# A change to a kernel

A Trainium2 kernel in raw Bass. Each change is traced through the code before it is run; then its result is given, and at the end why.

## The inputs

From the reference program:

~~~python
kernel_name = 'mk_flamingo_gated_d2_seqx_r8_30edf2'
~~~

The reference program's inputs, by name, type and shape:

~~~text
x: float32 [8, 256, 256]
ctx_1024: float32 [8, 64, 128]
g_xattn: float32 [2]
g_ffn: float32 [2]
L0_xattn_Wq: float32 [256, 2048]
L0_xattn_Wk: float32 [128, 2048]
L0_xattn_Wv: float32 [128, 2048]
L0_xattn_Wo: float32 [2048, 256]
L0_xattn_gq: float32 [128]
L0_xattn_gk: float32 [128]
L0_ffn_router_weight: float32 [64, 256]
L0_ffn_e_bias: float32 [64]
L0_ffn_w_gate: float32 [64, 256, 88]
L0_ffn_w_up: float32 [64, 256, 88]
L0_ffn_w_down: float32 [64, 88, 256]
L0_ffn_sh_gate: float32 [256, 88]
L0_ffn_sh_up: float32 [256, 88]
L0_ffn_sh_down: float32 [88, 256]
L1_xattn_Wq: float32 [256, 256]
L1_xattn_bq: float32 [256]
L1_xattn_Wk: float32 [128, 256]
L1_xattn_bk: float32 [256]
L1_xattn_Wv: float32 [128, 256]
L1_xattn_bv: float32 [256]
L1_xattn_Wkv_dca: float32 [128, 512]
L1_xattn_bkv_dca: float32 [512]
L1_xattn_qn_w: float32 [16]
L1_xattn_qn_b: float32 [16]
L1_xattn_kn_w: float32 [16]
L1_xattn_kn_b: float32 [16]
L1_xattn_kn_dca_w: float32 [16]
L1_xattn_kn_dca_b: float32 [16]
L1_xattn_Wo: float32 [256, 256]
L1_xattn_bo: float32 [256]
L1_ffn_gate_weight: float32 [8, 256]
L1_ffn_gate_up_weights: float32 [8, 352, 256]
L1_ffn_down_weights: float32 [8, 256, 176]
L1_ffn_shared_gate_up: float32 [704, 256]
L1_ffn_shared_down: float32 [256, 352]
~~~

## The kernel

This version passes the check below. Parts that the changes do not touch are left out, as marked.

~~~python
from contextlib import ExitStack
import concourse.bass as bass
from concourse import mybir
F32 = mybir.dt.float32
F32R = mybir.dt.float32r
I32 = mybir.dt.int32
ACT = mybir.ActivationFunctionType
ALU = mybir.AluOpType
AX = mybir.AxisListType
P = 128
B, SQ, DIM = 8, 256, 256
SKV, CDIM = 64, 128
# ... lines 13 to 15 left out
NG = NT // G
C = DIM // P
H0, D0 = 16, 128
# ... lines 19 to 25 left out
FC = -(-W1 // P)
# ... lines 27 to 29 left out
class Ring:
    def __init__(self, banks, full, free):
        self.banks, self.full, self.free = banks, full, free
    def end(self):
        return RingEnd(self)
class RingEnd:
    def __init__(self, ring):
        self.ring, self.base, self.even, self.k = ring, 0, 0, 0
    def at(self, before, each=0, i=0):
# ... lines 39 to 41 left out
        pos, bank = self.base + self.k, self.ring.banks[(self.even + self.k) % len(self.ring.banks)]
        self.k += 1
        return pos, bank
    def fill(self, pe):
        pos, bank = self._take()
        if not (isinstance(pos, int) and pos < len(self.ring.banks)):
            pe.wait_ge(self.ring.free, pos - len(self.ring.banks) + 1)
        return bank
    def read(self, eng):
        pos, bank = self._take()
        eng.wait_ge(self.ring.full, pos + 1)
        return bank
    def evacuated(self, eng, back=1):
        eng.wait_ge(self.ring.free, self.base + self.k - back + 1)
# ... lines 56 to 59 left out
        self.eng, self.sem, self.base, self.k = eng, sem, 0, 0
# ... lines 61 to 66 left out
    def wait(self, k=None):
        self.eng.wait_ge(self.sem, self.base + (self.k if k is None else k))
def flamingo(nc, a, out, stages=4):
    with ExitStack() as ctx:
        def sb(name, shape, dt=F32, scope=ctx):
            return scope.enter_context(nc.sbuf_tensor(name, shape, dt))
        def sem(name):
            return ctx.enter_context(nc.semaphore(name))
        bank = [ctx.enter_context(nc.psum_tensor(f"bank{n}", [P, 512], F32)) for n in range(8)]
        q_ring = Ring([bank[0], bank[1]], sem("q_full"), sem("q_free"))
        s_ring = Ring([bank[2], bank[3]], sem("s_full"), sem("s_free"))
# ... lines 78 to 89 left out
        same = ExitStack()
        xnT = sb("xnT", [P, C, G * P], scope=same)
        same.close()
# ... lines 93 to 104 left out
        before = sb("before", [P, 8, 8])
# ... lines 106 to 115 left out
        part = [soft[:, n // 4, (n % 4) * 256:(n % 4 + 1) * 256] for n in range(16)]
        ctx_rows = sb("ctx_rows", [P, CDIM])
        gqk = sb("gqk", [P, 2])
        gscale = sb("gscale", [P, 1])
        first = ExitStack()
        loaded = ExitStack()
        wq = sb("wq", [P, C, H0 * D0], scope=loaded)
        loaded.close()
# ... lines 124 to 139 stand in the diff
        prob = soft[:, 0, :]
        ksb = soft[:, 1:3, :].rearrange("p j (h d) -> p (j h) d", d=D0)
        ksq = attnT[:].rearrange("p b h t -> p (b h) t")
        kstat = sb("kstat", [P, 2, H0], scope=first)
        kT = sb("kT", [P, H0, P], scope=first)
        vw = sb("vw", [P, 2, 8, DIM], scope=first)
        qvar = sb("qvar", [P, G * H0], scope=first)
        rq = sb("rq", [P, G * H0], scope=first)
        first.close()
        rows = ExitStack()
        xw = sb("xw", [P, 2, G, ROW], scope=rows)
        y2_rows = sb("y2_rows", [P, 2, K0 * DIM], scope=rows)
        y2_sum = sb("y2_sum", [P, 2, DIM], scope=rows)
        keyT = sb("keyT", [P, T // 2], scope=rows)
        rows.close()
        gu_hi = sb("gu_hi", [P, 2 * G * ROW + 2 * K0 * DIM + 2 * DIM + T // 2], F32R)[:, 0:C * 5 * 4 * F1].rearrange(
            "p (c e g n) -> p c e g n", c=C, e=5, g=2)
        second = ExitStack()
        sh_g = sb("sh_g", [I0, G * P], scope=second)
        sh_h = sb("sh_h", [I0, G * P], scope=second)
        w_gu = sb("w_gu", [P, 4, 2, C, 2 * I0], scope=second)
        w_dn = sb("w_dn", [I0, 4, 2, DIM], scope=second)
        xg = sb("xg", [P, 4, 2, ROW], scope=second)
        xgT = sb("xgT", [P, 2, 2, C, P], scope=second)
        act_g = sb("act_g", [I0, 2, 2 * P], scope=second)
        act_h = sb("act_h", [I0, 2, 2 * P], scope=second)
        y = sb("y", [P, 4, 2, DIM], scope=second)
        src_now = sb("src_now", [P, 4, 2], I32, scope=second)
        dst_now = sb("dst_now", [P, 4, 2], I32, scope=second)
        second.close()
        loaded = ExitStack()
        gu1 = sb("gu1", [P, C, 5, 2, 2 * F1], scope=loaded)
        loaded.close()
# ... lines 173 to 183 left out
        heads = ExitStack()
        qk1_sq = sb("qk1_sq", [P, QK, D1], scope=heads)
        q1T = sb("q1T", [P, C, G * P], scope=heads)
        heads.close()
# ... lines 188 to 192 left out
        k_blocks = sb("k_blocks", [P, 2, C, 8, SKV])
# ... lines 194 to 196 left out
        ctx1T = sb("ctx1T", [P, 2, 3 * SKV])
# ... lines 198 to 202 left out
        bo1 = sb("bo1", [1, DIM])
        qn = sb("qn", [P, 2, D1])
        kn = sb("kn", [P, 2, D1])
        table = nc.dram_tensor("table", (T + 1, ROW), F32, kind="Internal").ap()
        y2 = nc.dram_tensor("y2", (K0 * T + E0 * CAP, DIM), F32, kind="Internal").ap()
        const_ready = sem("const_ready")
        ident_zero = sem("ident_zero")
        x_loaded = sem("x_loaded")
# ... lines 211 to 217 stand in the diff
        dve_chain = sem("dve_chain")
        wait_done, pe_wait_done, pool_wait_done = sem("wait_done"), sem("pe_wait_done"), sem("pool_wait_done")
        xn_ready = sem("xn_ready")
        kn_ready = sem("kn_ready")
        q2_ready = sem("q2_ready")
        q2_split = sem("q2_split")
        wq_rounded = sem("wq_rounded")
        wq_split = sem("wq_split")
# ... lines 226 to 268 left out
        c1_full = sem("c1_full")
        c1_ready = sem("c1_ready")
        w_rounded = sem("w_rounded")
        w_split = sem("w_split")
        xn_rounded = sem("xn_rounded")
        xn_split = sem("xn_split")
        gate_shifted = sem("gate_shifted")
        gate_exp = sem("gate_exp")
# ... lines 277 to 287 stand in the diff
        Q4, S4, T4 = Q3 + 4 * NQ, S3 + 4 * NQ, T3 + 4 * NQ
        QA, SA, TA = 4, 8, 18
        W3 = 8 + 2 * 6
        TF = 6
        Q5, S5, T5 = Q4 + QA * NG, S4 + SA * NG, T4 + TA * NG
        QM, SM, TM, TMF = 20, 20, 20, 4
        block = ctx.enter_context(nc.Block())
        @block.sync
        def _(sp):
# ... lines 297 to 305 stand in the diff
                           T_PREP + T_STEP * (m - 2) - T_HEADS + 2)
                sp.dma_start(ctx_rows[:], ctx_d[m * P:(m + 1) * P, :]).then_inc(ctx_loaded, 16)
            sp.wait_ge(zero_ready, 1)
            for n in range(NT):
                sp.dma_start(y2[n * P * K0:(n + 1) * P * K0, :].rearrange("(p k) d -> p k d", p=P),
                             zeros[:, 0:DIM].unsqueeze(1).to_broadcast([P, K0, DIM])).then_inc(zeroed, 16)
            sp.dma_start(table[T:T + 1, :], zeros[0:1, 0:ROW]).then_inc(table_stored, 16)
            table_d = table[0:T, :].rearrange("(n p) r -> p n r", p=P)
            with sp.Fori(0, NG) as i:
# ... lines 315 to 321 left out
            for e in done1.values():
# ... lines 323 to 333 left out
            for b0 in (0, SKV):
                sp.dma_start(bkv1[b0:b0 + MAIN, :], a["L1_bkv_main"].partition_broadcast(MAIN)).then_inc(w3_loaded, 16)
                sp.dma_start(bkv1[b0 + MAIN:b0 + SKV, :], a["L1_xattn_bkv_dca"].partition_broadcast(
                    SKV - MAIN)).then_inc(w3_loaded, 16)
                for n, name in enumerate(("w", "b")):
                    sp.dma_start(kn[b0:b0 + MAIN, n, :], a["L1_xattn_kn_" + name].partition_broadcast(MAIN)).then_inc(
                        w3_loaded, 16)
                    sp.dma_start(kn[b0 + MAIN:b0 + SKV, n, :], a["L1_xattn_kn_dca_" + name].partition_broadcast(
                        SKV - MAIN)).then_inc(w3_loaded, 16)
# ... lines 343 to 345 left out
            with sp.Fori(1, NQ) as i:
# ... lines 347 to 361 left out
            def next_context(i):
                sp.wait_ge(t_ring.full, T4 + 1 if i is first_group else T4 + TF + TA * (i - 1) + 1)
# ... lines 364 to 369 left out
            full = (FC - 1) * P
            sp.dma_start(dn1[:, 0:FC - 1, :], a["L1_down"][0:full, :].rearrange("(f p) n -> p f n", p=P)).then_inc(
                w4_loaded, 16)
            sp.dma_start(dn1[0:W1 - full, FC - 1, :], a["L1_down"][full:W1, :]).then_inc(w4_loaded, 16)
            sp.dma_start(gate1[:], a["L1_gateT"].rearrange("(c p) e -> p c e", p=P)).then_inc(w4_loaded, 16)
            with sp.Fori(1, NG - 1) as i:
# ... lines 376 to 382 left out
        def _(pool):
# ... lines 384 to 392 left out
            pool.affine_select(out=before[:], in_=before[:], compare_op=ALU.is_gt, fill=0.0,
                               base=0, pattern=[[1, 8], [-1, 8]], channel_multiplier=0).then_inc(r_const, 1)
            pool.affine_select(out=ident[:], in_=ident[:], compare_op=ALU.not_equal, fill=1.0,
# ... lines 396 to 401 left out
            with pool.Fori(0, NG) as i:
# ... lines 403 to 426 left out
            with pool.Fori(0, NQ - 1) as i:
                experts(i, False)
            experts(NQ - 1, True)
            def combine(i):
                for j in range(G):
                    r, base = y2_rows[:, j % 2], 4 * (G * (i - 2) + j)
                    pool.wait_ge(y2_loaded[j % 2], 16 * (2 * i + j // 2 + 1))
                    for n, half in enumerate((4 * DIM, 2 * DIM, DIM)):
                        pool.tensor_tensor(r[:, 0:half], r[:, 0:half], r[:, half:2 * half],
# ... lines 436 to 451 left out
            def key_blocks(i):
                pool.wait_ge(t_ring.free, T4 + TA * i + (TF - 2 if i is first_group else 0))
                for b in range(2):
                    for c in range(C):
                        pool.tensor_tensor(
                            k_blocks[:, b, c], k1T[:, c, b * SKV:(b + 1) * SKV].unsqueeze(1).to_broadcast([P, 8, SKV]),
                            head_mask[:].unsqueeze(2).to_broadcast([P, 8, SKV]), ALU.mult).then_inc(k_blocks_ready, 1)
# ... lines 459 to 462 left out
            pool.affine_select(out=head_mask[:], in_=head_mask[:], compare_op=ALU.is_ge, fill=0.0, base=0,
                               pattern=[[-D1, 8]], channel_multiplier=1).then_inc(mask_step, 1)
            pool.wait_ge(mask_step, 2)
            pool.affine_select(out=head_mask[:], in_=head_mask[:], compare_op=ALU.is_ge, fill=0.0, base=D1 - 1,
# ... lines 467 to 472 left out
            with pool.Fori(1, NG - 1) as i:
# ... lines 474 to 479 left out
        def _(dve):
            qr = q_ring.end()
# ... lines 482 to 522 left out
                    dve.tensor_scalar(xn[:, j, :], x[:, G * i + j, :], mv[:, j, 0:1], rstd[:, j:j + 1],
                                      ALU.subtract, ALU.mult).then_inc(xn_ready, 1)
            def normed(i, eps):
                row_stats(i)
                row_roots(eps)
                row_apply(i)
            NORMED_CHAIN = 2 * G + 1 + ROOT_CHAIN
            def keys_in():
# ... lines 531 to 540 stand in the diff
                ch.wait()
                ch.add(dve.tensor_reduce(kstat[:, 0, :], ksq[:], AX.X, ALU.add))
                ch.wait()
                ch.add(dve.tensor_scalar(kstat[:, 0, :], kstat[:, 0, :], 1.0 / D0, EPS0, ALU.mult, ALU.add))
                ch.wait()
                inverse_root(kstat[:, 1, :], kstat[:, 0, :], H0)
                dve.tensor_tensor(ksb[:], ksb[:], over_head(kstat[:, 1, :], D0), ALU.mult).then_inc(kn_ready, 1)
            def over(v):
                return v.unsqueeze(2).to_broadcast([P, H0, SKV])
# ... lines 550 to 559 left out
            def softmax_pieces(i, par):
                def tile(j):
                    return raw[:, par, j, :].rearrange("p (h k) -> p h k", h=H0)
# ... lines 563 to 578 left out
                def divide(j, before):
                    if before is not None:
                        dve.wait_ge(t_ring.full, before)
# ... lines 582 to 586 left out
            keys_in()
            dve.wait_ge(gqk_loaded, 32)
            dve.scalar_tensor_tensor(out=gscale[:], in0=gqk[:, 0:1], scalar=float(D0) ** -0.5,
                                     in1=gqk[:, 1:2], op0=ALU.mult, op1=ALU.mult).then_inc(gqk_ready, 1)
            key_norm(1)
# ... lines 592 to 596 left out
            for g in range(4):
                dve.wait_ge(wq_rounded, g + 1)
                w = slice(512 * g, 512 * (g + 1))
                dve.tensor_tensor(wq_lo[:, :, w], wq[:, :, w], wq_hi[:, :, w], ALU.subtract).then_inc(wq_split, 1)
            def step(i, first_, last):
                qr.at(Q_PREP, Q_STEP, i)
                ch.at(PREP_CHAIN + STEP_CHAIN * i - (0 if first_ else SOFT_CHAIN))
                by_norm, maximum, shift, sums, divide = softmax_pieces(i - 1, (i + 1) % 2)
                t0 = T_PREP + T_STEP * i - T_HEADS + (0 if last else 2)
# ... lines 606 to 611 left out
                if not first_:
                    dve.wait_ge(s_ring.free, S_PREP + S_STEP * (i - 1) + 8)
                for h in range(H0):
                    dve.tensor_copy(qT[:, h % 3, :], qr.read(dve)[:]).then_inc(q_ring.free, 1)
# ... lines 616 to 621 left out
                                piece(j)
                    if h == 12 and not last:
                        row_stats(i + 1)
                    if h == 15 and not last:
                        row_roots(EPS0)
                dve.wait_ge(q_norm, 2 * i + 1)
                dve.tensor_copy(n_rows[:], n_bank[0:H0, :]).then_inc(n_copied, 1)
                if not last:
# ... lines 630 to 641 stand in the diff
                assert first_ or last or ch.k == STEP_CHAIN, (ch.k, STEP_CHAIN)
            dve.wait_ge(gates_ready, 1)
            dve.wait_ge(x_rest_loaded, 16)
            step(0, True, False)
            with dve.Fori(1, NG - 1) as i:
                step(i, False, False)
            step(NG - 1, False, True)
            normed(0, EPS0)
            def shared_product(i):
                qr.at(Q2, QR, i)
                for half in range(2):
                    dve.wait_ge(s_ring.free, S2 + SR * i + half + 1)
                    h = slice(half * 2 * P, (half + 1) * 2 * P)
                    dve.tensor_tensor(sh_h[:, h], sh_g[:, h], qr.read(dve)[0:I0, 0:2 * P],
                                      ALU.mult).then_inc(q_ring.free, 1)
            dve.wait_ge(s_ring.free, S_PREP + S_STEP * (NG - 1) + 8)
            by_norm, maximum, shift, sums, divide = softmax_pieces(NG - 1, (NG - 1) % 2)
            T_LAST = T2 - T_HEADS + TRF
# ... lines 660 to 702 left out
            for e in done1.values():
# ... lines 704 to 706 left out
            def route(i, last):
                ch.at(ROUTE_BASE + ROUTE_CHAIN * i)
                dve.wait_ge(t_ring.free, T2 + TRF + TR * i)
# ... lines 710 to 758 left out
                for half in range(2):
                    dve.tensor_tensor(keys2[:, :, half, :], tiles(t1), tiles(sel), ALU.mult).then_inc(key_ready, 1)
# ... lines 761 to 777 left out
            with dve.Fori(0, NG - 1) as i:
# ... lines 779 to 781 left out
            dve.wait_ge(t_ring.free, T2 + TR * NG)
# ... lines 783 to 808 left out
            def experts(i, last):
                qr.at(Q3, 4, i)
                for q in range(4):
                    if not (last and q):
                        stage_source(i + (q + 3) // 4, (q + 3) % 4)
                    dve.wait_ge(s_ring.free, S3 + 4 * i + q + 1)
                    b = qr.read(dve)
                    dve.tensor_tensor(act_h[:, q % 2, :], act_g[:, q % 2, :], b[0:I0, 0:2 * P],
                                      ALU.mult).then_inc(q_ring.free, 1)
# ... lines 818 to 827 left out
            with dve.Fori(1, NQ - 1) as i:
                experts(i, False)
            experts(NQ - 1, True)
            def project_keys(par):
                b = qr.read(dve)[:].rearrange("p (s h d) -> p s h d", s=2, h=H1)
                bias = bkv1[:].rearrange("p (s h d) -> p s h d", s=2, h=H1)
                def values(o, bt, v_):
                    rows = slice(o * SKV, (o + 1) * SKV)
                    return dve.tensor_tensor(
                        v_blocks[rows, par, bt, :, o, :], v_[rows].rearrange("p (q o) d -> p q o d", o=2)[:, :, o, :],
                        bias[rows, 1].rearrange("p (q o) d -> p q o d", o=2)[:, :, o, :], ALU.add)
                for o in range(2):
                    values(o, o, b[:, 1])
                dve.tensor_tensor(qk1[:, G * H1:QK, :], b[:, 0], bias[:, 0], ALU.add).then_inc(q_ring.free, 1)
                b = qr.read(dve)[:, 0:DIM].rearrange("p (h d) -> p h d", h=H1)
                values(0, 1, b)
                values(1, 0, b).then_inc(q_ring.free, 1)
            def project_queries():
                for half in range(2):
                    dve.tensor_tensor(
                        qk1[:, 2 * half * H1:2 * (half + 1) * H1, :].rearrange("p (j h) d -> p j (h d)", j=2),
                        qr.read(dve)[:].rearrange("p (j n) -> p j n", j=2),
                        bq1[:].unsqueeze(1).to_broadcast([P, 2, DIM]), ALU.add).then_inc(q_ring.free, 1)
            def centre(i):
                qr.evacuated(dve)
# ... lines 853 to 876 left out
            SPANS = ((0, MAIN), (MAIN, SKV))
# ... lines 878 to 880 left out
            def soft2_front(i, j):
                dve.wait_ge(s_ring.free, S4 + SA * i + 2 * j + 2)
# ... lines 883 to 910 left out
            def attention(i, norm, last):
                ch.at(ATT_BASE + FRONT_CHAIN + NORMED_CHAIN + ATT_CHAIN * i)
                qr.at(Q4 + QA, QA, i)
# ... lines 914 to 967 left out
            qr.at(Q4)
# ... lines 969 to 994 left out
            with dve.Fori(0, NG - 2) as i:
# ... lines 996 to 1018 left out
            def products(i, j):
                for p in range(5):
                    dve.wait_ge(s_ring.free, S5 + SM * i + 5 * j + p + 1)
                    b = qr.read(dve)
# ... lines 1023 to 1028 left out
                    ins.then_inc(q_ring.free, 1)
            def mixture(i, last):
                ch.at(MIX_BASE + MIX_CHAIN * i)
                qr.at(Q5, QM, i)
# ... lines 1033 to 1057 left out
            with dve.Fori(0, NG - 1) as i:
# ... lines 1059 to 1062 left out
        def _(act):
            sr, tr, qr = s_ring.end(), t_ring.end(), q_ring.end()
            act.dma_start(gates[:, 0:2], a["g_xattn"].partition_broadcast(P)).then_inc(gates_loaded, 16)
            act.dma_start(gates[:, 2:4], a["g_ffn"].partition_broadcast(P)).then_inc(gates_loaded, 16)
# ... lines 1067 to 1072 left out
            def context_in(par):
                act.activation(ctxK[:], tr.read(act)[:, 0:P], ACT.Copy).then_inc(t_ring.free, 1)
                b = tr.read(act)
                act.activation(ctxV[:, par, 0:P], b[:, 0:P], ACT.Copy)
                act.activation(ctxV[:, par, P:P + SKV], b[:, 0:SKV], ACT.Copy).then_inc(t_ring.free, 1)
            def keys_in():
                for g in range(4):
                    act.activation(kT[:, 4 * g:4 * g + 4, :], tr.read(act)[:].rearrange(
                        "p (h k) -> p h k", h=4), ACT.Copy, scale=gscale[:]).then_inc(t_ring.free, 1)
            def values_in():
                for p in range(8):
                    b = sr.read(act)
                    lo = vw[0:SKV, :, p, :]
                    act.activation(lo, b[0:SKV, :].rearrange("p (b n) -> p b n", b=2), ACT.Copy)
                    act.activation(vw[SKV:P, 0, p, :], b[SKV:P, DIM:2 * DIM], ACT.Copy)
                    act.activation(vw[SKV:P, 1, p, :], b[SKV:P, 0:DIM], ACT.Copy).then_inc(s_ring.free, 1)
            def exponential(i, j, par):
                act.wait_ge(shifted, G * i + j + 1)
                v = raw[:, par, j, :]
                act.activation(v, v, ACT.Exp).then_inc(exp_done, 1)
            def attn_out(j):
                for g in range(2):
                    act.activation(attnT[:, j % 2, 4 * g:4 * g + 4, :], tr.read(act)[:].rearrange(
                        "p (h t) -> p h t", h=4), ACT.Copy).then_inc(t_ring.free, 1)
            def tokens_in():
                for c in range(C):
                    b = tr.read(act)
# ... lines 1100 to 1115 stand in the diff
                tr.at(T_PREP - (0 if first_ else T_HEADS), T_STEP, i)
                if not last:
                    context_in((i + 1) % 2)
                def scores_out(pair):
                    b = sr.read(act)
                    act.activation(raw[:, i % 2, :, 2 * pair * SKV:2 * (pair + 1) * SKV],
                                   b[:].rearrange("p (j n) -> p j n", j=G), ACT.Copy).then_inc(s_ring.free, 1)
                exps, outs = {2: 0, 3: 1, 8: 2, 12: 3}, {5: 0, 8: 1, 12: 2, 15: 3}
                for h in range(H0):
                    qr.skip(1)
                    qr.evacuated(act)
# ... lines 1127 to 1137 left out
                values_in()
                if not last:
                    tokens_in()
                    keys_in()
            step(0, True, False)
            with act.Fori(1, NG - 1) as i:
                step(i, False, False)
            step(NG - 1, False, True)
            def route_front(i):
                sr.at(S2, SR, i)
                for c in range(C):
                    act.activation(xnT[:, c, :], tr.read(act)[:], ACT.Copy).then_inc(t_ring.free, 1)
                act.wait_ge(table_stored, 16 * i if i is not first_group else 16)
                act.activation(xw[:, i % 2, :, 0:DIM], xn[:], ACT.Copy)
                act.activation(sigs[:, i % 2, :], tr.read(act)[:, 0:G * E0], ACT.Sigmoid).then_inc(t_ring.free, 1)
                if i is not first_group:
                    act.wait_ge(q_ring.free, Q2 + QR * i)
                for half in range(2):
                    act.activation(sh_g[:, half * 2 * P:(half + 1) * 2 * P], sr.read(act)[0:I0, 0:2 * P],
                                   ACT.Silu).then_inc(s_ring.free, 1)
            first_group = 0
            exponential(NG - 1, 0, (NG - 1) % 2)
            tr.at(T2 - T_HEADS)
# ... lines 1161 to 1166 left out
            for e in done1.values():
                act.wait_ge(e, 1)
            def route(i, half, last):
                tr.at(T2 + TRF, TR, i)
                if not last:
                    route_front(i + 1)
                rows = slice(half * E0, (half + 1) * E0)
                act.activation(keyT[rows, bass.ds(G * P * (i - half * (NG // 2)), G * P)], tr.read(act)[rows, :],
                               ACT.Copy).then_inc(t_ring.free, 1)
            with act.Fori(0, NG // 2) as i:
                route(i, 0, False)
            with act.Fori(NG // 2, NG - 1) as i:
                route(i, 1, False)
            route(NG - 1, 1, True)
            tr.at(T2 + TR * NG)
            act.activation(slotsT[:], tr.read(act)[:, 0:E0], ACT.Copy).then_inc(t_ring.free, 1)
            def transposed(q):
                act.activation(xgT[:, q % 2], tr.read(act)[:].rearrange(
                    "p (e c t) -> p e c t", e=2, c=C), ACT.Copy).then_inc(t_ring.free, 1)
            def experts(i, last):
                tr.at(T3 + 1, 4, i)
                sr.at(S3, 4, i)
                for q in range(4):
                    act.activation(act_g[:, q % 2, :], sr.read(act)[0:I0, 0:2 * P],
                                   ACT.Silu).then_inc(s_ring.free, 1)
# ... lines 1192 to 1195 left out
            with act.Fori(0, NQ - 1) as i:
                experts(i, False)
            experts(NQ - 1, True)
            def front(i):
                b = tr.read(act)
                for kind, (lo, hi) in enumerate(((0, MAIN), (MAIN, SKV))):
                    dst = ctx1T[:, kind, :].rearrange("p (b k) -> p b k", b=3)
                    src = b[:, 0:P].rearrange("p (b k) -> p b k", b=2)
                    act.activation(dst[:, 0:2, lo:hi], src[:, :, lo:hi], ACT.Copy)
                    ins = act.activation(dst[:, 2, lo:hi], src[:, 0, lo:hi], ACT.Copy)
                ins.then_inc(t_ring.free, 1)
                for c in range(C):
                    act.activation(xnT[:, c, :], tr.read(act)[:], ACT.Copy).then_inc(t_ring.free, 1)
# ... lines 1209 to 1211 left out
            def keys1_in():
                act.activation(k1T[:], tr.read(act)[:, 0:C * P].rearrange("p (c t) -> p c t", c=C),
                               ACT.Copy).then_inc(t_ring.free, 1)
            def queries1_in():
                for c in range(C):
                    act.activation(q1T[:, c, :], tr.read(act)[:], ACT.Copy).then_inc(t_ring.free, 1)
            def scores_in(i):
                for j in range(G):
                    for c in range(C):
                        act.activation(soft[:, j, c * 512:(c + 1) * 512], sr.read(act)[:], ACT.Copy,
                                       scale=float(D1) ** -0.5).then_inc(s_ring.free, 1)
            def mixture_front():
                for c in range(C):
                    b = tr.read(act)
                    act.activation(xnT_hi[:, c, :], b[:], ACT.Copy)
                    act.activation(xnT[:, c, :], b[:], ACT.Copy).then_inc(t_ring.free, 1)
                act.drain().then_inc(xn_rounded, 1)
                for half in range(2):
                    act.activation(logits[:, half * 2 * E1:(half + 1) * 2 * E1], tr.read(act)[:, 0:2 * E1],
                                   ACT.Copy).then_inc(t_ring.free, 1)
# ... lines 1232 to 1234 left out
            def attention(i, last):
                sr.at(S4 + SA, SA, i)
# ... lines 1237 to 1242 left out
                def attn_out(j):
                    for g in range(2):
                        act.activation(attnT[:, j % 2, 4 * g:4 * g + 4, :], tr.read(act)[:].rearrange(
                            "p (h t) -> p h t", h=4), ACT.Copy).then_inc(t_ring.free, 1)
                def context_out(j):
                    act.activation(c1T[:, j % 2], tr.read(act)[:, 0:DIM].rearrange("p (c t) -> p c t", c=C),
                                   ACT.Copy).then_inc(t_ring.free, 1)
                def round_weights(p):
                    act.activation(gu_hi[:, :, p], gu1[:, :, p], ACT.Copy).then_inc(w_rounded, 1)
# ... lines 1252 to 1284 left out
            sr.at(S4)
# ... lines 1286 to 1291 left out
            with act.Fori(0, NG - 1) as i:
                attention(i, False)
            attention(NG - 1, True)
            def mixture(i, last):
                sr.at(S5, SM, i)
                tr.at(T5 + TMF, TM, i)
                def silu(j):
                    for p in range(5):
                        b = sr.read(act)
                        act.wait_ge(q_ring.free, Q5 + QM * i + 5 * j + p - 1)
                        act.activation(sg[:, (j + p) % 2, :], b[:, 0:2 * F1], ACT.Silu).then_inc(s_ring.free, 1)
                def act_out(j):
                    for g in range(4):
                        n = min(4, FC - 4 * g)
                        act.activation(attn_flat[:, 4 * g:4 * g + n, :], tr.read(act)[:, 0:n * P].rearrange(
                            "p (f t) -> p f t", f=n), ACT.Copy).then_inc(t_ring.free, 1)
# ... lines 1308 to 1321 left out
            with act.Fori(0, NG - 1) as i:
# ... lines 1323 to 1325 left out
        def _(pe):
            qr, sr, tr = q_ring.end(), s_ring.end(), t_ring.end()
            def context_in(m):
                pe.wait_ge(ctx_loaded, 16 * (m + 1))
                for _ in range(2):
                    pe.transpose(tr.fill(pe)[:, 0:P], ctx_rows[:], ident[:]).then_inc(t_ring.full, 1)
            def keys():
                for g in range(4):
                    pe.matmul(qr.fill(pe)[:], ctxK[:], wk[:, 512 * g:512 * (g + 1)],
                              start=True, stop=True).then_inc(q_ring.full, 1)
            def transpose_keys(m):
                pe.wait_ge(kn_ready, m + 1)
                for g in range(4):
                    b = tr.fill(pe)
# ... lines 1340 to 1361 stand in the diff
                for c in range(C):
                    b = tr.fill(pe)
                    for j in range(G):
                        mm = pe.transpose(b[:, j * P:(j + 1) * P], xn[:, j, c * P:(c + 1) * P], ident[:])
                    mm.then_inc(t_ring.full, 1)
                tr.evacuated(pe)
            pe.wait_ge(const_ready, 2)
            context_in(0)
            tr.evacuated(pe)
# ... lines 1371 to 1377 stand in the diff
                    b = tr.fill(pe)
                    for k in range(4):
                        at = (4 * g + k) * P
                        mm = pe.transpose(b[:, k * P:(k + 1) * P], prob[:, at:at + P], ident[:])
                    mm.then_inc(t_ring.full, 1)
            def output(i, j):
                tr.evacuated(pe)
                pe.wait_ge(o_read, G * i + j + 2)
# ... lines 1386 to 1389 left out
            def step(i, first_, last):
                qr.at(Q_PREP, Q_STEP, i)
                sr.at(S_PREP, S_STEP, i)
                tr.at(T_PREP - (0 if first_ else T_HEADS), T_STEP, i)
# ... lines 1394 to 1397 left out
                def scores(h, done):
                    qr.evacuated(pe, done - h)
                    pe.wait_ge(q2_split, H0 * i + h + 1)
                    place = [(h ^ 1) if j >= 2 else h for j in range(G)]
                    for half in range(2):
                        at, row = slice(half * 2 * P, (half + 1) * 2 * P), place[2 * half]
                        for n, v in enumerate((q2_hi, q2_lo)):
                            mm = pe.matmul(n_bank[0:H0, at], band_r[:, H0 - 1 - row:2 * H0 - 1 - row],
                                           v[:, h % 3, at], start=(h == half == n == 0),
                                           stop=(h == H0 - 1 and half == n == 1))
                    if h == H0 - 1:
                        mm.then_inc(q_norm, 1)
                    if h % 2 == 0:
                        s_bank[0] = sr.fill(pe)
                    for j in range(G):
                        at = (2 * j + place[j] % 2) * SKV
                        mm = pe.matmul(s_bank[0][:, at:at + SKV], qT[:, h % 3, j * P:(j + 1) * P],
                                       kT[:, h, (j // 2) * SKV:(j // 2 + 1) * SKV], start=True, stop=True)
                    if h % 2:
                        mm.then_inc(s_ring.full, 1)
                turns, outs = {5: 0, 8: 1, 12: 2, 15: 3}, {6: 0, 9: 1, 13: 2}
                for h in range(H0):
                    b = qr.fill(pe)
# ... lines 1421 to 1424 left out
                    for n, (w, v, c) in enumerate(terms):
                        mm = pe.matmul(b[:], w[:, c, h * D0:(h + 1) * D0], v[:, c, :],
                                       start=(n == 0), stop=(n == len(terms) - 1))
                    mm.then_inc(q_ring.full, 1)
# ... lines 1429 to 1439 left out
                    keys()
                pe.wait_ge(n_copied, i + 1)
                pe.sem_inc(pe_wait_done, 1)
                for j in range(G):
                    mm = pe.transpose(n_bank[:, j * H0:(j + 1) * H0], n_rows[:, j * P:(j + 1) * P],
                                      ident[0:H0, 0:H0])
                mm.then_inc(q_norm, 1)
                values(i % 2)
# ... lines 1448 to 1457 stand in the diff
                qr.at(Q2, QR, i)
                sr.at(S2, SR, i)
                transpose_xn(NG + i)
                b = tr.fill(pe)
                for j in range(G):
                    for c in range(C):
                        mm = pe.matmul(b[:, j * E0:(j + 1) * E0], xnT[:, c, j * P:(j + 1) * P], rwT[:, c, :],
                                       start=(c == 0), stop=(c == C - 1))
                mm.then_inc(t_ring.full, 1)
                for half in range(2):
                    for ring, end, o in ((s_ring, sr, 0), (q_ring, qr, I0)):
                        b = end.fill(pe)
                        for c in range(C):
                            mm = pe.matmul(b[0:I0, 0:2 * P], sh_gu[:, c, o:o + I0],
                                           xnT[:, c, half * 2 * P:(half + 1) * 2 * P], start=(c == 0),
                                           stop=(c == C - 1))
                        mm.then_inc(ring.full, 1)
            pe.wait_ge(r_loaded, 64)
            tr.at(T2 - T_HEADS)
# ... lines 1477 to 1481 left out
            def route(i, last):
                tr.at(T2 + TRF, TR, i)
                if not last:
                    route_front(i + 1)
                pe.wait_ge(q_ring.free, Q2 + QR * (i + 1))
# ... lines 1487 to 1491 left out
                b = tr.fill(pe)
# ... lines 1493 to 1495 left out
                mm.then_inc(t_ring.full, 1)
            with pe.Fori(0, NG - 1) as i:
                route(i, False)
            route(NG - 1, True)
            tr.at(T2 + TR * NG)
            pe.wait_ge(slots_ready, 1)
            pe.transpose(tr.fill(pe)[:, 0:E0], slots[:], ident[0:E0, 0:E0]).then_inc(t_ring.full, 1)
            def transpose_rows(i, q):
                pe.wait_ge(xg_loaded[q], 32 * (i + 1))
                b = tr.fill(pe)
# ... lines 1506 to 1509 left out
                mm.then_inc(t_ring.full, 1)
            def experts(i, last):
                qr.at(Q3, 4, i)
                sr.at(S3, 4, i)
                tr.at(T3 + 1, 4, i)
                for q in range(4):
                    pe.wait_ge(w_loaded[q], 32 * (i + 1))
                    tr.evacuated(pe)
                    for ring, end, o in ((s_ring, sr, 0), (q_ring, qr, I0)):
                        b = end.fill(pe)
# ... lines 1520 to 1523 left out
                        mm.then_inc(ring.full, 1)
                    if not (last and q == 3):
                        transpose_rows(i + (q + 1) // 4, (q + 1) % 4)
                    qr.evacuated(pe)
# ... lines 1528 to 1540 left out
            with pe.Fori(1, NQ - 1) as i:
# ... lines 1542 to 1544 left out
            def front(i):
                pe.wait_ge(ctx_loaded, 16 * (NG + i + 1))
                pe.transpose(tr.fill(pe)[:, 0:P], ctx_rows[:], ident[:]).then_inc(t_ring.full, 1)
                if i is not first_group:
                    transpose_xn(2 * NG + i)
                else:
                    tr.evacuated(pe)
                for swapped in range(2):
                    b = qr.fill(pe)[:, 0:DIM] if swapped else qr.fill(pe)[:]
                    for kind in range(2):
                        w = wkv1[:, kind, :]
                        mm = pe.matmul(b, ctx1T[:, kind, swapped * SKV:swapped * SKV + P],
                                       w[:, DIM:2 * DIM] if swapped else w, start=(kind == 0), stop=(kind == 1))
                    mm.then_inc(q_ring.full, 1)
                if i is first_group:
                    transpose_xn(2 * NG + i)
            def project_queries():
                for half in range(2):
                    b = qr.fill(pe)
                    for k in range(2):
                        j = 2 * half + k
# ... lines 1566 to 1568 left out
                    mm.then_inc(q_ring.full, 1)
            def keys1(i):
                pe.wait_ge(k1_ready, i + 1)
                b = tr.fill(pe)
# ... lines 1573 to 1576 left out
                mm.then_inc(t_ring.full, 1)
            def queries1(i):
                pe.wait_ge(q1_ready, i + 1)
                for c in range(C):
                    b = tr.fill(pe)
# ... lines 1582 to 1585 left out
                    mm.then_inc(t_ring.full, 1)
            def scores1(i):
                pe.wait_ge(t_ring.free, T4 + TF + TA * i)
                pe.wait_ge(k_blocks_ready, 4 * (i + 1))
                for j in range(G):
                    for c in range(C):
                        pe.matmul(sr.fill(pe)[:], q1T[:, c, j * P:(j + 1) * P],
                                  k_blocks[:, j // 2, c].rearrange("p h k -> p (h k)"), start=True,
                                  stop=True).then_inc(s_ring.full, 1)
            def mixture_front(i):
                transpose_xn(3 * NG + i)
                for half in range(2):
                    b = tr.fill(pe)
                    for k in range(2):
                        j = 2 * half + k
# ... lines 1601 to 1603 left out
                    mm.then_inc(t_ring.full, 1)
            def attention(i, last):
                qr.at(Q4 + QA, QA, i)
                sr.at(S4 + SA, SA, i)
# ... lines 1608 to 1614 left out
                def transpose_attn(j):
                    pe.wait_ge(attn_ready, NT + 2 * (G * i + j) + 2)
                    for g in range(2):
                        b = tr.fill(pe)
# ... lines 1619 to 1621 left out
                        mm.then_inc(t_ring.full, 1)
                    place["a", j] = tr.k
                def contexts(j):
                    tr.evacuated(pe, tr.k - place["a", j] + 1)
# ... lines 1626 to 1631 left out
                def transpose_context(j):
                    pe.wait_ge(c1_ready, G * i + j + 1)
                    b = tr.fill(pe)
                    for c in range(C):
                        mm = pe.transpose(b[:, c * P:(c + 1) * P], c1[:, j % 2, c * P:(c + 1) * P], ident[:])
                    mm.then_inc(t_ring.full, 1)
                    place["c", j] = tr.k
                def output(j):
                    tr.evacuated(pe, tr.k - place["c", j] + 1)
# ... lines 1641 to 1669 left out
            qr.at(Q4)
            sr.at(S4)
# ... lines 1672 to 1677 left out
            with pe.Fori(0, NG - 1) as i:
                attention(i, False)
            attention(NG - 1, True)
            def mixture(i, last):
                qr.at(Q5, QM, i)
                sr.at(S5, SM, i)
                tr.at(T5 + TMF, TM, i)
                def gates_ups(j):
                    for p in range(5):
                        for o, (ring, end) in enumerate(((s_ring, sr), (q_ring, qr))):
                            b = end.fill(pe)
# ... lines 1689 to 1693 left out
                            mm.then_inc(ring.full, 1)
                def down(j):
                    pe.wait_ge(q_ring.free, Q5 + QM * i + 5 * (j + 1))
                    for g in range(4):
                        b = tr.fill(pe)
# ... lines 1699 to 1702 left out
                        mm.then_inc(t_ring.full, 1)
                    pe.wait_ge(o_read, G * (3 * NG + i) + j + 1)
                    for f in range(FC):
                        n = min(P, W1 - f * P)
                        if f % 4 == 0:
                            tr.evacuated(pe, 4 - f // 4)
# ... lines 1709 to 1716 left out
                down(1)
                gates_ups(3)
                if not last:
                    mixture_front(i + 1)
                down(2)
                down(3)
            attn_flat = attnT[:].rearrange("p b f t -> p (b f) t")
            pe.wait_ge(w_split, 5)
# ... lines 1725 to 1731 stand in the diff
        "L1_xattn_kn_b", "L1_xattn_kn_dca_w", "L1_xattn_kn_dca_b", "L1_xattn_Wo", "L1_xattn_bo"]
def kernel(**inputs):
    import numpy as np
    import concourse.bacc as bacc
    from concourse.bass_utils import run_bass_kernel_spmd as run
# ... lines 1737 to 1742 stand in the diff
    gu = np.asarray(inputs["L1_ffn_gate_up_weights"]).reshape(E1, 2, F1, DIM)
    shared = np.asarray(inputs["L1_ffn_shared_gate_up"]).reshape(2, 2, F1, DIM).transpose(1, 0, 2, 3)
    gu = np.concatenate([gu, shared], axis=0).reshape(5, 2, 2, F1, DIM)
    laid_out["L1_gu"] = gu.transpose(4, 0, 2, 1, 3).reshape(DIM, 5, 2, 2 * F1)
    down = np.asarray(inputs["L1_ffn_down_weights"]).transpose(0, 2, 1).reshape(E1 * F1, DIM)
    laid_out["L1_down"] = np.concatenate([down, np.asarray(inputs["L1_ffn_shared_down"]).T], axis=0)
    for name, parts in (("L1_kv_main", ("L1_xattn_Wk", "L1_xattn_Wv")), ("L1_bkv_main", ("L1_xattn_bk", "L1_xattn_bv"))):
        kv = np.concatenate([np.asarray(inputs[p]) for p in parts], axis=-1)
        laid_out[name] = kv.reshape(-1, H1, 2, D1).transpose(0, 2, 1, 3).reshape(kv.shape)
    laid_out["L1_gateT"] = np.asarray(inputs["L1_ffn_gate_weight"]).T
    for name, v in laid_out.items():
        v = np.ascontiguousarray(v)
# ... lines 1755 to 1760 left out
~~~

## The check

Each version is built for the chip and then run in the instruction-level simulator with its race detector on. The run must end, and the outputs must be finite and agree with the reference within bounds. A version can fail by a data race, a semaphore race, a deadlock, NaN or inf, wrong values, a read of memory that it has not written, or a refusal by the build. The simulator fills memory that was never written with NaN and refuses most reads of bytes that still belong to an earlier tile.

## Change 1, to the kernel above

~~~diff
--- before.py
+++ after.py
@@ -124,16 +124,14 @@
         wq_lo = sb("wq_lo", [P, C, H0 * D0], F32R, scope=first)
         wq_hi = sb("wq_hi", [P, C, H0 * D0], F32R, scope=first)
         wk = sb("wk", [P, H0 * D0], scope=first)
-        wv = sb("wv", [P, H0 * D0], scope=first)
+        wvT = sb("wvT", [D0, H0, CDIM], scope=first)
         wo = sb("wo", [P, H0, DIM], scope=first)
+        wvo = wo
         ctxK = sb("ctxK", [P, P], scope=first)
         ctxV = sb("ctxV", [P, 2, 3 * SKV], scope=first)
         raw = sb("raw", [P, 2, G, H0 * SKV], scope=first)
         qT = sb("qT", [P, 3, G * P], scope=first)
         xnT_top = sb("xnT_top", [P, C, G * P], F32R, scope=first)
-        values_space = ExitStack()
-        vT = sb("vT", [P, H0, P], scope=values_space)
-        values_space.close()
         q2_hi = sb("q2_hi", [P, 3, G * P], F32R, scope=first)
         q2_lo = sb("q2_lo", [P, 3, G * P], F32R, scope=first)
         q2 = [soft[:, 3, 0:512], soft[:, 3, 512:1024]]
@@ -211,7 +209,8 @@
         x_rest_loaded = sem("x_rest_loaded")
         gates_loaded = sem("gates_loaded")
         gates_ready = sem("gates_ready")
-        wk_loaded, wq_loaded, wv_loaded, wo_loaded = (sem(f"{w}_loaded") for w in ("wk", "wq", "wv", "wo"))
+        wk_loaded, wq_loaded, wv_loaded = (sem(f"{w}_loaded") for w in ("wk", "wq", "wv"))
+        wo_loaded = [sem(f"wo_loaded{n}") for n in range(2)]
         gqk_loaded = sem("gqk_loaded")
         gqk_ready = sem("gqk_ready")
         ctx_loaded = sem("ctx_loaded")
@@ -277,11 +276,11 @@
         x_d = a["x"].rearrange("b t d -> (b t) d").rearrange("(n p) d -> p n d", p=P)
         out_d = out.rearrange("b t d -> (b t) d").rearrange("(n p) d -> p n d", p=P)
         ctx_d = a["ctx_1024"].rearrange("b s c -> (b s) c")
-        Q_PREP, Q_STEP = 4, 24
-        S_PREP, S_STEP = 0, 16
+        Q_PREP, Q_STEP = 4, 20
+        S_PREP, S_STEP = 8, 16
         T_PREP, T_STEP = 8, 16
         T_HEADS = 8
-        Q2, S2, T2 = Q_STEP * NG, S_STEP * NG, T_STEP * NG
+        Q2, S2, T2 = Q_STEP * NG, S_PREP + S_STEP * NG, T_STEP * NG
         QR, SR, TR, TRF = 2, 2, 4, 3
         Q3, S3, T3 = Q2 + QR * NG, S2 + SR * NG, T2 + TR * NG + 1
         NQ = E0 // 8
@@ -297,9 +296,11 @@
             sp.dma_start(x[:, 0:G, :], x_d[:, 0:G, :]).then_inc(x_loaded, 16)
             sp.dma_start(ctx_rows[:], ctx_d[0:P, :]).then_inc(ctx_loaded, 16)
             sp.dma_start(wk[:], a["L0_xattn_Wk"]).then_inc(wk_loaded, 16)
+            wo_d = a["L0_xattn_Wo"].rearrange("(h p) n -> p h n", p=P)
+            sp.dma_start(wvT[:], a["L0_xattn_WvT"]).then_inc(wv_loaded, 16)
+            sp.dma_start(wo[:, 0:H0 // 2], wo_d[:, 0:H0 // 2]).then_inc(wo_loaded[0], 16)
             sp.dma_start(wq[:], a["L0_xattn_Wq"].rearrange("(c p) n -> p c n", p=P)).then_inc(wq_loaded, 16)
-            sp.dma_start(wv[:], a["L0_xattn_Wv"]).then_inc(wv_loaded, 16)
-            sp.dma_start(wo[:], a["L0_xattn_Wo"].rearrange("(h p) n -> p h n", p=P)).then_inc(wo_loaded, 16)
+            sp.dma_start(wo[:, H0 // 2:H0], wo_d[:, H0 // 2:H0]).then_inc(wo_loaded[1], 16)
             sp.dma_start(x[:, G:NT, :], x_d[:, G:NT, :]).then_inc(x_rest_loaded, 16)
             for m in range(1, NG):
                 sp.wait_ge(t_ring.full, 2 if m == 1 else T_PREP + 2 if m == 2 else
@@ -531,10 +532,6 @@
                 for g in range(4):
                     dve.tensor_copy(ksb[:, 4 * g:4 * g + 4, :], qr.read(dve)[:].rearrange(
                         "p (h d) -> p h d", h=4)).then_inc(q_ring.free, 1)
-            def values_in():
-                for g in range(4):
-                    dve.tensor_copy(vT[:, 4 * g:4 * g + 4, :], qr.read(dve)[:].rearrange(
-                        "p (h d) -> p h d", h=4)).then_inc(q_ring.free, 1)
             def key_norm(back):
                 qr.evacuated(dve, back)
                 ch.add(dve.tensor_tensor(ksq[:], ksb[:], ksb[:], ALU.mult))
@@ -630,12 +627,11 @@
                     keys_in()
                 if not first_:
                     out(3)
-                values_in()
                 dve.wait_ge(q_norm, 2 * i + 2)
                 ch.add(dve.tensor_scalar(qvar[:], n_bank[:, 0:G * H0], 1.0 / D0, EPS0, ALU.mult, ALU.add))
                 if not last:
                     row_apply(i + 1)
-                    key_norm(5)
+                    key_norm(1)
                     split_tokens(i + 1)
                 ch.wait()
                 inverse_root(rq[:], qvar[:], G * H0)
@@ -1100,16 +1096,22 @@
                     act.activation(xnT_top[:, c, :], b[:], ACT.Copy)
                     act.activation(xnT[:, c, :], b[:], ACT.Copy).then_inc(t_ring.free, 1)
                 act.drain().then_inc(xnT_rounded, 1)
+            def fold_in(half):
+                for p in range(4 * half, 4 * half + 4):
+                    act.activation(wvo[:, 2 * p:2 * p + 2, :], sr.read(act)[:].rearrange("p (o n) -> p o n", o=2),
+                                   ACT.Copy).then_inc(s_ring.free, 1)
             context_in(0)
             tokens_in()
             act.wait_ge(gates_loaded, 32)
             act.activation(gates[:], gates[:], ACT.Tanh).then_inc(gates_ready, 1)
-            act.wait_ge(gqk_ready, 1)
-            keys_in()
+            fold_in(0)
             act.wait_ge(wq_loaded, 16)
             for g in range(4):
                 w = slice(512 * g, 512 * (g + 1))
                 act.activation(wq_hi[:, :, w], wq[:, :, w], ACT.Copy).then_inc(wq_rounded, 1)
+            act.wait_ge(gqk_ready, 1)
+            keys_in()
+            fold_in(1)
             def step(i, first_, last):
                 qr.at(Q_PREP, Q_STEP, i)
                 sr.at(S_PREP, S_STEP, i)
@@ -1340,22 +1342,22 @@
                     for k in range(4):
                         mm = pe.transpose(b[:, k * P:(k + 1) * P], ksb[:, 4 * g + k, :], ident[:])
                     mm.then_inc(t_ring.full, 1)
-            def values(par):
-                for g in range(4):
-                    b = qr.fill(pe)
-                    for k in range(4):
-                        h = 4 * g + k
-                        at = SKV * (h % 2)
-                        mm = pe.matmul(b[:, k * P:(k + 1) * P], wv[:, h * D0:(h + 1) * D0],
-                                       ctxV[:, par, at:at + P], start=True, stop=True)
-                    mm.then_inc(q_ring.full, 1)
-                for p in range(8):
-                    if p % 2 == 0:
-                        qr.evacuated(pe, 4 - p // 2)
+            def fold(half):
+                if half == 0:
+                    pe.wait_ge(wv_loaded, 16)
+                pe.wait_ge(wo_loaded[half], 16)
+                for p in range(4 * half, 4 * half + 4):
                     b = sr.fill(pe)
                     for o in range(2):
-                        mm = pe.matmul(b[:, o * DIM:(o + 1) * DIM], vT[:, 2 * p + o, :], wo[:, 2 * p + o, :],
+                        mm = pe.matmul(b[:, o * DIM:(o + 1) * DIM], wvT[:, 2 * p + o, :], wo[:, 2 * p + o, :],
                                        start=True, stop=True)
+                    mm.then_inc(s_ring.full, 1)
+            def values(par):
+                for p in range(8):
+                    b = sr.fill(pe)
+                    for o in range(2):
+                        mm = pe.matmul(b[:, o * DIM:(o + 1) * DIM], ctxV[:, par, o * SKV:o * SKV + P],
+                                       wvo[:, 2 * p + o, :], start=True, stop=True)
                     mm.then_inc(s_ring.full, 1)
             def transpose_xn(m):
                 pe.wait_ge(xn_ready, G * (m + 1))
@@ -1371,7 +1373,9 @@
             pe.wait_ge(wk_loaded, 16)
             keys()
             transpose_xn(0)
+            fold(0)
             transpose_keys(0)
+            fold(1)
             def transpose_attn(i, j):
                 pe.wait_ge(attn_ready, G * i + j + 1)
                 for g in range(2):
@@ -1448,10 +1452,8 @@
                 if not last:
                     transpose_xn(i + 1)
                     transpose_keys(i + 1)
-            pe.wait_ge(wv_loaded, 16)
-            pe.wait_ge(wo_loaded, 16)
             step(0, True, False)
-            with pe.Fori(1, NG - 1) as i:
+            for i in range(1, NG - 1):
                 step(i, False, False)
             step(NG - 1, False, True)
             def route_front(i):
@@ -1725,7 +1727,7 @@
             with pe.Fori(0, NG - 1) as i:
                 mixture(i, False)
             mixture(NG - 1, True)
-_INS = ["x", "ctx_1024", "g_xattn", "g_ffn", "L0_xattn_Wq", "L0_xattn_Wk", "L0_xattn_Wv", "L0_xattn_Wo",
+_INS = ["x", "ctx_1024", "g_xattn", "g_ffn", "L0_xattn_Wq", "L0_xattn_Wk", "L0_xattn_Wo",
         "L0_xattn_gq", "L0_xattn_gk", "L0_ffn_e_bias", "L0_ffn_w_down", "L0_ffn_sh_down",
         "L1_xattn_Wq", "L1_xattn_bq",
         "L1_xattn_Wkv_dca", "L1_xattn_bkv_dca", "L1_xattn_qn_w", "L1_xattn_qn_b", "L1_xattn_kn_w",
@@ -1737,6 +1739,7 @@
     nc = bacc.Bacc("TRN2", target_bir_lowering=False, num_devices=1)
     arrays, args = {}, {}
     laid_out = {name: inputs[name] for name in _INS}
+    laid_out["L0_xattn_WvT"] = np.asarray(inputs["L0_xattn_Wv"]).reshape(CDIM, H0, D0).transpose(2, 1, 0)
     laid_out["L0_ffn_router_weightT"] = np.asarray(inputs["L0_ffn_router_weight"]).T
     laid_out["L0_ffn_w_gu"] = np.concatenate([inputs["L0_ffn_w_gate"], inputs["L0_ffn_w_up"]], axis=2)
     laid_out["L0_ffn_sh_gu"] = np.concatenate([inputs["L0_ffn_sh_gate"], inputs["L0_ffn_sh_up"]], axis=1)
~~~

### Trace

1. Hunks in order.
- SBUF: `wv` becomes `wvT [D0, H0, CDIM]`, `wvo = wo` is an alias, and `vT` with its `values_space` goes.
- Semaphores: `wo_loaded` becomes a list of two.
- Constants: `Q_STEP` 24→20, `S_PREP` 0→8, `S2` gains `S_PREP`.
- SP: `wvT` and two halves of `wo` are loaded, in a new order.
- DVE: `values_in` goes, and `key_norm(5)` becomes `key_norm(1)`.
- ACT: `fold_in` is added, and `keys_in` moves after the `wq_hi` rounding.
- PE: `values` is rewritten, `fold` added, two load waits removed, and the step loop unrolled in Python.
- Host: `L0_xattn_WvT` replaces `L0_xattn_Wv`.

2. Space. `wv` held 16·128·4 = 8192 bytes per partition, and `wvT` holds the same. `vT` was closed before `q2_hi` was allocated, so `q2_hi` lay at its address; removing it shifts nothing later and cannot raise the peak. `wq_lo` still lies over the closed `wq` by design. Closed.

3. Algebra. The host array is `reshape(CDIM, H0, D0).transpose(2, 1, 0)`, so `wvT[d,h,c] = Wv[c, h*128+d]`. The Trainium skill gives a matmul as `lhsT.T @ rhs`. Fold, head h: lhsT `[d,c]`, rhs `wo[d, n]`, result `[c, n]` = Wv_h·Wo_h. `values`: lhsT `ctxV[c, token]` at offset `o * SKV`, rhs `wvo[c, n]`, result `[token, n]`. The old code used offset `SKV * (h % 2)`, and h = 2p+o gives the same o. Layout in the bank is `o*DIM`, as before, so `values_in` on ACT still fits. Two groups with `start=True` share a bank, but each is one matmul at disjoint columns, so clearing bits loses no data. Rounding changes only at fp32 level. Operand shapes: K = 128, M = 128, N = 256, all SBUF F32 into PSUM; legal.

4. Does the alias lose `wo` before it is read? Pair p reads `wo[:, 2p]` and `wo[:, 2p+1]`; `mm.then_inc(s_ring.full, 1)` fires after both, since matmuls complete in program order. ACT's `sr.read(act)` waits for full ≥ p+1, then writes only heads 2p, 2p+1. PE meanwhile reads heads from 2p+2 on. The second half's DMA writes heads 8 to 15; `fold(1)` waits for `wo_loaded[1]` before its matmuls, and ACT writes those heads only after them. Closed.

5. s_ring by hand. PE prep takes positions 0..7: 0 and 1 without wait, 2 waits free ≥ 1, 7 waits free ≥ 6. ACT reads 0..3 in `fold_in(0)` and 4..7 in `fold_in(1)`. Step 0 starts at base 8, an even position on a two-bank ring, so bank[2] follows bank[3]. Per step: 8 score banks and 8 value banks, 16 in all. Step 0 covers 8..23, step 1 24..39, step 3 56..71. B·SQ/P = 16 token tiles and `G * P` = 512 give NG = 4, and S2 = 8 + 64 = 72. DVE's score waits use `S_PREP + S_STEP * (i - 1) + 8`, so step 0's eight score releases finish at 16, which matches. Closed.

6. q_ring by hand. Prep: 4 key banks. A middle step takes 16 queries and 4 keys = 20; the last takes 16. Total 4 + 3·20 + 16 = 80 = `Q_STEP * NG`. Step 1 starts at 24, even. ACT uses the same named constants in `qr.at`. Closed.

7. `key_norm(back)`. DVE after `keys_in` has k = 20; `evacuated(dve, 1)` waits free ≥ base + 20, the last key copy. Formerly k = 24 and back 5 gave base + 20. The prep call was already `key_norm(1)`. `ch` counts are untouched, because `values_in` added nothing to the chain.

8. When does PE see `wvo` written? The prep fills only reach a wait of free ≥ 6. In step 0 the score fill at position 8 waits free ≥ 7, and position 9 (h = 2) waits free ≥ 8. Only ACT's `fold_in` has incremented up to there, so all sixteen heads are written. `values(0)` comes after all scores. This closes the read.

9. `ctxV` reuse. ACT at the start of step i writes `ctxV[:, (i+1) % 2]`, last read by `values` in step i−1. ACT's `values_in` in step i−1 waited for s_full of all eight banks whose matmuls read it. Directly ordered now. The first fill of `ctxV` is guarded by `tr.evacuated(pe)` after `context_in(0)`; later ones by t_ring waits for higher positions before `values`.

10. What did the removed waits carry? PE's `qr.evacuated(pe, 4 - p // 2)` guarded only `vT`; bank reuse is still guarded by `qr.fill`. DVE's `values_in` also told DVE that PE was past its earlier matmuls, which matters since `ksq` is `attnT`, read by PE's output matmuls. `dve.wait_ge(q_norm, 2 * i + 2)` remains before `key_norm(1)`, and that increment sits on PE transposes issued after the query loop. The placement of the last output lies in lines left out (1429 to 1439), which precede those transposes. `out(3)` also precedes it on DVE. Step 0 has no outputs. `n_bank`: PE's next-step writes follow `transpose_xn(i + 1)`, which waits for `xn_ready` incremented after the `qvar` read on DVE.

11. Deadlock in prep. PE: context, keys, xn transposes, fold(0), key transposes, fold(1). ACT: context (t 0,1), tokens (t 2,3), Tanh, fold_in(0), wq rounding, keys_in (t 4..7), fold_in(1). t_ring order agrees. fold(0) waits for loads SP issues before its first printed wait. Key transposes wait for `kn_ready`, which needs DVE's key copies only. ACT's `wq_loaded` wait does not depend on PE. `gscale` is still guarded by `gqk_ready`. DVE waits for `wq_rounded` after its keys are normed, so no loop closes. T_PREP stays 8.

12. Is `kT` ready for scores? fold(1) position 6 waits free ≥ 5, which ACT reaches only after `keys_in`; position 8 waits 7. Ordered.

13. Does unrolling the PE loop break anything? `range(1, NG - 1)` is 1, 2; step(0) and step(NG−1) already take ints through the same code. `fill` skips its wait only for positions under the ring size, and these are 24 and up. Other engines run their own `Fori` with the same counts.

14. `vw` reuse: ACT's `values_in` waits on matmuls issued after the previous outputs, as before. Later phases overlay `first`; the handshakes `done1` are partly left out, but `wo` was already read by the last step and `wvT` is read only in prep.

15. Weighing. No fault was found. The riskiest new access is PE reading `wvo`, which ACT wrote over `wo`; it closes by `pe.wait_ge(self.ring.free, pos - len(self.ring.banks) + 1)` at position 9. Remaining doubt lies in left-out waits. The forecast is a pass.

Verdict before the run: it passes the check (chance of passing: 88 in 100).

### Result

The version passed the check. It also gave the right result on a Trainium2 chip.

## Why change 1 passed

A near version failed with a data race:

~~~text
PsumBankConflict: PSUM bank conflict (core 0): Activation READ(bank2) and the earlier PE WRITE(bank2) both use PSUM bank 2, partitions 0-31, and nothing orders them: the earlier instruction is PE instruction #1322 and engine Activation is only synchronized with PE instructions through #1320.
Prior Instruction I-6821 :  PE Matmult out=[dt.float32@bank2_set:[[512, 88], [1, 256]]] in=[dt.float32@xnT_set+512:[[1024, 128], [1, 256]], dt.float32@sh_gu_set+176:[[352, 128], [1, 88]]] start_tensor_calc=False stop_tensor_calc=True tile_size=(128, 128) tile_position=(0, 0)  update:S[s_full]++1
[cut]
~~~

From that version to this one:

~~~diff
--- before.py
+++ after.py
@@ -281,5 +281,5 @@
         T_PREP, T_STEP = 8, 16
         T_HEADS = 8
-        Q2, S2, T2 = Q_STEP * NG, S_STEP * NG, T_STEP * NG
+        Q2, S2, T2 = Q_STEP * NG, S_PREP + S_STEP * NG, T_STEP * NG
         QR, SR, TR, TRF = 2, 2, 4, 3
         Q3, S3, T3 = Q2 + QR * NG, S2 + SR * NG, T2 + TR * NG + 1
~~~

The prep fold now sends eight banks through `s_ring`: `fold` fills them on PE and `fold_in` releases them on ACT. Every later wait on `s_full` and `s_free` counts from a base, so all bases must move by eight. `S_PREP, S_STEP = 8, 16` moves the steps, and `Q2, S2, T2 = Q_STEP * NG, S_PREP + S_STEP * NG, T_STEP * NG` moves everything after them. With NG = 4 the steps end at 8 + 64 = 72, so S2 is 72; S3, S4 and S5 are built on it.

The near version kept `S_STEP * NG` = 64. `route_front` on ACT does `sr.at(S2, SR, i)`, then `sr.read(act)`, which waits for `s_full` at position + 1. With base 64 the first reads wait for 65 and 66, values the last step's own banks already supply, since `s_full` reaches 72 before any shared-expert fill. The wait therefore no longer covers the matmul whose bank is read. The message shows this: an Activation READ of bank2 against a PE Matmult with `sh_gu_set+176` and `xnT_set+512`, updating `S[s_full]++1`, with Activation synchronized only through PE #1320, not #1322. The rule comes from the ring code (`eng.wait_ge(self.ring.full, pos + 1)`) and the message.

The trace in hindsight. The forecast was right. Step 5 decided it: eight prep banks, sixteen per step, S2 = 8 + 64 = 72, the very sum the near version lacked. One number in step 13 is false: 24 is where `q_ring` and `s_ring` start in step 1, but `tr.at(T_PREP - (0 if first_ else T_HEADS), T_STEP, i)` starts `t_ring` at 16; that is still beyond any ring's size, as there are only eight banks, so its conclusion stands. Step 11 says that `kn_ready` needs the key copies only, and leaves out `dve.wait_ge(gqk_loaded, 32)`, which stands before `key_norm(1)` and which the change does not touch. Step 10 rested on left-out lines for the last output's placement before `q_norm`, and step 14 on the partly left-out `done1` handshakes; the pass settles both for the simulator. Step 15 named the `wvo` read as riskiest, which step 8 closes: position 9 waits for free ≥ 8, all of `fold_in`. The near version shows that the base after the steps was as delicate, and step 5 had closed it.

To carry over. When a change adds fills and reads to a ring counted by absolute semaphore values, recount the running total at the end of each phase and check that every later base includes the added prologue, not only the first loop's base.
